# A change to a kernel

A Trainium2 kernel in Tile for eight cores. Each change is traced through the code before it is run; then its result is given, and at the end why.

## The inputs

From the reference program:

~~~python
kernel_name = 'mk_decoder_preln_d1_seqx_r8_8033e1'
~~~

The reference program's inputs, by name, type and shape, before any split over the cores:

~~~text
x: bfloat16 [8, 256, 128]
ctx_1024: bfloat16 [8, 1601, 128]
fside_BxS2_0: bfloat16 [8, 1601]
L0_attn_WQ_w: bfloat16 [128, 128]
L0_attn_WQ_b: bfloat16 [128]
L0_attn_WK_w: bfloat16 [128, 128]
L0_attn_WK_b: bfloat16 [128]
L0_attn_WV_w: bfloat16 [128, 128]
L0_attn_WV_b: bfloat16 [128]
L0_attn_Wo_w: bfloat16 [128, 128]
L0_attn_Wo_b: bfloat16 [128]
L0_xattn_wq: bfloat16 [128, 128]
L0_xattn_bq: bfloat16 [128]
L0_xattn_wk: bfloat16 [128, 128]
L0_xattn_bk: bfloat16 [128]
L0_xattn_wv: bfloat16 [128, 128]
L0_xattn_bv: bfloat16 [128]
L0_xattn_wo: bfloat16 [128, 128]
L0_xattn_bo: bfloat16 [128]
L0_ffn_gate_w: bfloat16 [8, 128]
L0_ffn_w_gate: bfloat16 [8, 128, 256]
L0_ffn_w_up: bfloat16 [8, 128, 256]
L0_ffn_w_down: bfloat16 [8, 256, 128]
~~~

## The kernel

This version passes the check below.

~~~python
import numpy as np
import ml_dtypes
from concourse import mybir, bass
BF = mybir.dt.bfloat16
F16 = mybir.dt.float16
F32 = mybir.dt.float32
ENG = mybir.EngineType
ALU = mybir.AluOpType
ACT = mybir.ActivationFunctionType
SCALE = float(1.0 / np.sqrt(8.0))
SHIFT = 24.0
NEG = -60000.0
B8 = ("core_a", "core_b", "hbm")
def input_shard_spec():
    return {
        "x": (B8, None, None),
        "ctx_1024": (B8, None, None),
        "fside_BxS2_0": (B8, None),
    }
def _tables():
    d = np.arange(128)
    j = d % 8
    perm = np.zeros((128, 128), np.float32)
    for e in range(128):
        if e % 8 < 4:
            perm[e + 4, e] = -1.0
        else:
            perm[e - 4, e] = 1.0
    eye = np.eye(128, dtype=np.float32)
    freq = 1.0 / 10000.0 ** (2.0 * np.arange(4) / 8.0)
    ang = freq[j % 4][:, None] * np.arange(256)[None, :]
    rowm = (d // 32)[:, None] == np.arange(4)[None, :]
    f32 = np.concatenate([np.cos(ang), np.sin(ang), rowm], 1).astype(np.float32)
    mask = np.where(d[:, None] > d[None, :], NEG, 0.0)
    hm = ((d // 8) % 4)[:, None, None] == np.arange(4)[None, :, None]
    hm = np.broadcast_to(hm, (128, 4, 128)).reshape(128, 512)
    hind = (d // 8)[:, None] == np.arange(16)[None, :]
    bm = d[:, None] == np.arange(16)[None, :]
    f16 = np.concatenate([eye, perm, mask, hm, hind, bm], 1).astype(np.float16)
    return f32, f16, eye.astype(ml_dtypes.bfloat16)
def kernel(tc, ins, outs):
    nc = tc.nc
    out = outs[0]
    V, S, T, G = nc.vector, nc.scalar, nc.tensor, nc.gpsimd
    t32, t16, tbf = _tables()
    d32 = nc.inline_tensor(t32, name="kt32")
    d16 = nc.inline_tensor(t16, name="kt16")
    dbf = nc.inline_tensor(tbf, name="ktbf")
    with (
        tc.sbuf_pool(name="const", bufs=1) as cp,
        tc.sbuf_pool(name="work", bufs=2) as wp,
        tc.sbuf_pool(name="pp", bufs=6) as pp,
        tc.psum_pool(name="ps", bufs=1) as ps,
    ):
        def big():
            return ps.tile([128, 1024], F32, name="big", tag="big", bufs=3)
        def small():
            return ps.tile([128, 512], F32, name="misc", tag="misc", bufs=1)
        def new_acc():
            return ps.tile([128, 512], F32, name="acc", tag="acc", bufs=1)
        ctxm = tc.manual_schedule(engines={ENG.PE, ENG.Activation, ENG.DVE, ENG.Pool, ENG.SP})
        ctxm.__enter__()
        def load(name, src, shape, eng=None, dt=BF):
            t = cp.tile(shape, dt, name=name)
            (eng or nc.sync).dma_start(out=t[:], in_=src)
            return t
        def row(n):
            return ins[n][:].rearrange("(o p) -> o p", o=1)
        def tl(name, shape, dt=F32):
            return cp.tile(shape, dt, name=name)
        tiny = tl("tiny", [128, 2])
        V.memset(tiny[:], 0.0)
        zt = tl("zt", [128, 512], F16)
        G.memset(zt[:], 0.0)
        nhalf = tl("nhalf", [128, 1])
        G.memset(nhalf[:], -0.5)
        S.activation(tiny[:, 1:2], tiny[:, 0:1], ACT.Exp)
        x_sb = tl("x_sb", [128, 2, 128], BF)
        xin = ins["x"][0].rearrange("(c p) d -> p c d", p=128)
        nc.sync.dma_start(out=x_sb[:, 0, :], in_=xin[:, 0, :])
        tb = tl("tb", [128, t16.shape[1]], F16)
        nc.sync.dma_start(out=tb[:, 0:256], in_=d16[:, 0:256])
        vecA = tl("vecA", [2, 128], BF)
        G.dma_start(out=vecA[0:1, :], in_=row("L0_attn_WQ_b"))
        G.dma_start(out=vecA[1:2, :], in_=row("L0_attn_WK_b"))
        WK = load("WK", ins["L0_attn_WK_w"][:, :], [128, 128])
        WQ = load("WQ", ins["L0_attn_WQ_w"][:, :], [128, 128])
        cs = load("cs", d32[:, :], [128, 516], dt=F32)
        nc.sync.dma_start(out=x_sb[:, 1, :], in_=xin[:, 1, :])
        nc.sync.dma_start(out=tb[:, 256:], in_=d16[:, 256:])
        WV = load("WV", ins["L0_attn_WV_w"][:, :], [128, 128])
        ctx = ins["ctx_1024"][0]
        ctxn = tl("ctxn", [128, 13, 128], BF)
        vecB = tl("vecB", [4, 128], BF)
        nc.sync.dma_start(out=ctxn[:, 0:12, :], in_=ctx[0:1536, :].rearrange("(p t) d -> p t d", t=12))
        for i, n in enumerate(["L0_attn_WV_b", "L0_xattn_bk"]):
            nc.sync.dma_start(out=vecB[i : i + 1, :], in_=row(n))
        Wo = load("Wo", ins["L0_attn_Wo_w"][:, :], [128, 128])
        IB = load("IB", dbf[:, :], [128, 128])
        wk = load("wk", ins["L0_xattn_wk"][:, :], [128, 128])
        for i, n in enumerate(["L0_xattn_bq", "L0_xattn_bv"]):
            nc.gpsimd.dma_start(out=vecB[2 + i : 3 + i, :], in_=row(n))
        ro1 = load("ro1", row("L0_attn_Wo_b"), [1, 128])
        wq = load("wq", ins["L0_xattn_wq"][:, :], [128, 128])
        wv = load("wv", ins["L0_xattn_wv"][:, :], [128, 128])
        wo = load("wo", ins["L0_xattn_wo"][:, :], [128, 128])
        ro2 = load("ro2", row("L0_xattn_bo"), [1, 128])
        nc.sync.dma_start(out=ctxn[0:65, 12, :], in_=ctx[1536:1601, :])
        gw = load("gw", ins["L0_ffn_gate_w"][:, :], [8, 128])
        wg = load("wg", ins["L0_ffn_w_gate"].rearrange("e d f -> d e f"), [128, 8, 256])
        wu = load("wu", ins["L0_ffn_w_up"].rearrange("e d f -> d e f"), [128, 8, 256])
        wd = load("wd", ins["L0_ffn_w_down"].rearrange("e (p t) d -> p e t d", t=2), [128, 8, 2, 128])
        I16, PERM, MASK = tb[:, 0:128], tb[:, 128:256], tb[:, 256:384]
        HM3 = tb[:, 384:896].rearrange("p (i q) -> p i q", i=4)
        HIND, BM = tb[:, 896:912], tb[:, 912:928]
        COS, SIN, ROWM = cs[:, 0:256], cs[:, 256:512], cs[:, 512:516]
        def warm(n, cols=512, tag=big):
            p = tag()
            for _ in range(n):
                T.matmul(out=p[:, 0:cols], lhsT=zt[:, 0:128], rhs=zt[:, 0:cols], start=True, stop=True, skip_group_check=True)
        warm(5, tag=new_acc)
        wl = tl("wl", [128, 14], BF)
        fs = ins["fside_BxS2_0"]
        G.dma_start(out=wl[:, 0:12], in_=fs[0, 0:1536].rearrange("(p t) -> p t", t=12))
        G.dma_start(out=wl[0:64, 12:13], in_=fs[0, 1536:1600].rearrange("(p o) -> p o", o=1))
        etile = tl("etile", [128, 8])
        G.memset(etile[:], float(np.e))
        vself = tl("vself", [128, 2, 16, 10], F16)
        V.memset(vself[:, :, :, 8:10], 1.0)
        nshift = tl("nshift", [128, 1])
        V.memset(nshift[:], -SHIFT)
        ones = tl("ones", [128, 128], BF)
        V.memset(ones[:], 1.0)
        KP = tl("KP", [128, 2, 128], BF)
        K13 = tl("K13", [128, 128], BF)
        VP = tl("VP", [128, 8, 2, 9], BF)
        def ln_stats(src, tag):
            mv = wp.tile([128, 2], F32, name="mv" + tag, tag="mv", bufs=3)
            st = wp.tile([128, 6], F32, name="st" + tag, tag="st")
            V.bn_stats(out=st[:], in_=src)
            V.bn_aggr(out=mv[:], in_=st[:])
            r2 = wp.tile([128, 1], F32, name="r2" + tag, tag="r2", bufs=3)
            V.tensor_scalar(out=mv[:, 1:2], in0=mv[:, 1:2], scalar1=1e-5, scalar2=None, op0=ALU.add)
            G.tensor_tensor(out=r2[:], in0=mv[:, 1:2], in1=nhalf[:], op=ALU.pow)
            return mv, r2
        def ln_apply(src, mv, r2, tag):
            xn = wp.tile([128, 128], F16, name="xn" + tag, tag="xn")
            V.tensor_scalar(out=xn[:], in0=src, scalar1=mv[:, 0:1], scalar2=r2[:], op0=ALU.subtract, op1=ALU.mult)
            return xn
        def transpose_to(dst, src, eng=None):
            p = ps.tile([128, 128], F16, name="tp", tag="misc", bufs=1)
            T.transpose(out=p[:], in_=src, identity=I16)
            if eng is S:
                S.copy(out=dst, in_=p[:])
            else:
                V.tensor_copy(out=dst, in_=p[:])
        WT = tl("WT", [128, 640], BF)
        xnT = tl("xnT", [128, 256], F16)
        bqk = tl("bqk", [128, 2], BF)
        colB = tl("colB", [128, 4])
        ln = [None, None]
        ln[0] = ln_stats(x_sb[:, 0, :], "a0")
        wt = big()
        T.matmul(out=wt[:, 0:256], lhsT=WK[:], rhs=tb[:, 0:256], start=True, stop=True)
        T.matmul(out=wt[:, 256:512], lhsT=WQ[:], rhs=tb[:, 0:256], start=True, stop=True)
        S.copy(out=WT[:, 0:512], in_=wt[:, 0:512])
        m = small()
        T.matmul(out=m[:, 0:2], lhsT=vecA[0:2, :], rhs=I16[0:2, 0:2], start=True, stop=True)
        xn = [None, None]
        xn[0] = ln_apply(x_sb[:, 0, :], *ln[0], "a0")
        V.tensor_copy(out=bqk[:], in_=m[:, 0:2])
        ln[1] = ln_stats(x_sb[:, 1, :], "a1")
        prs = [None, None]
        def qkv_T(c):
            transpose_to(xnT[:, c * 128 : (c + 1) * 128], xn[c][:])
        def qkv_bias(c):
            pr = prs[c] = big()
            for i, (mat, b) in enumerate([(I16, 1), (I16, 0), (PERM, 1), (PERM, 0)]):
                o = (i // 2) * 512 + (i % 2) * 128
                T.matmul(out=pr[:, o : o + 128], lhsT=mat, rhs=bqk[:, b : b + 1].to_broadcast([128, 128]), start=i % 2 == 0, stop=False, skip_group_check=True)
        def qkv_proj(c):
            pr = prs[c]
            cc = slice(c * 128, (c + 1) * 128)
            for i, w in enumerate([0, 2, 1, 3]):
                o = (i // 2) * 512 + (i % 2) * 128
                T.matmul(out=pr[:, o : o + 128], lhsT=WT[:, w * 128 : (w + 1) * 128], rhs=xnT[:, cc], start=False, stop=True, skip_group_check=True)
        rope = tl("rope", [128, 2, 2, 128], F16)
        Qc = [tl(f"qc{c}", [128, 4, 128], F16) for c in range(2)]
        def qkv_rope(c):
            cc = slice(c * 128, (c + 1) * 128)
            pr = prs[c]
            ta = wp.tile([128, 2, 128], F32, name="ta")
            tb2 = wp.tile([128, 2, 128], F32, name="tb2")
            cb = COS[:, cc].unsqueeze(1).to_broadcast([128, 2, 128])
            sb = SIN[:, cc].unsqueeze(1).to_broadcast([128, 2, 128])
            V.tensor_tensor(out=ta[:], in0=pr[:, 0:256].rearrange("p (i q) -> p i q", i=2), in1=cb, op=ALU.mult)
            V.tensor_tensor(out=tb2[:], in0=pr[:, 512:768].rearrange("p (i q) -> p i q", i=2), in1=sb, op=ALU.mult)
            V.tensor_tensor(out=rope[:, c], in0=ta[:], in1=tb2[:], op=ALU.add)
            V.tensor_tensor(out=Qc[c][:], in0=rope[:, c, 1, :].unsqueeze(1).to_broadcast([128, 4, 128]), in1=HM3, op=ALU.mult)
        def qkv_v(c):
            vp = small()
            T.matmul(out=vp[:, 0:128], lhsT=xnT[:, c * 128 : (c + 1) * 128], rhs=WT[:, 512:640], start=True, stop=True)
            S.copy(out=vself[:, c, :, 0:8], in_=vp[:, 0:128].rearrange("p (h j) -> p h j", h=16))
        def s_mask(sc):
            for u in range(2):
                T.matmul(out=sc[:, u * 512 : (u + 1) * 512], lhsT=I16, rhs=MASK.unsqueeze(1).to_broadcast([128, 4, 128]), start=True, stop=False)
        def s_scores(sc, c, kt, half):
            for u in range(2):
                r = slice(64 * half + 32 * u, 64 * half + 32 * u + 32)
                T.matmul(out=sc[:, u * 512 : (u + 1) * 512], lhsT=rope[r, kt, 0, :], rhs=Qc[c][r].rearrange("p i q -> p (i q)"), start=kt != c, stop=True)
        def s_exp(sc):
            P = pp.tile([128, 1024], BF, name="P", tag="P")
            S.activation(P[:], sc[:], ACT.Exp, scale=SCALE, bias=nshift[:])
            return P
        def s_av(acc, P, kt, half, first):
            for hh in range(8):
                h = half * 8 + hh
                T.matmul(out=acc[:, h * 10 : h * 10 + 10], lhsT=P[:, hh * 128 : (hh + 1) * 128], rhs=vself[:, kt, h, :], start=first and hh == 0, stop=True, skip_group_check=True)
        xb = tl("xb", [128, 2, 128])
        bo2 = tl("bo2", [128, 128])
        WoT = tl("WoT", [128, 128], BF)
        x1 = tl("x1", [128, 2, 128])
        x2 = tl("x2", [128, 2, 128])
        xb2 = tl("xb2", [128, 2, 128])
        yc = [tl(f"y{c}", [128, 128], BF) for c in range(2)]
        every = [tl(f"every{c}", [128, 8, 128], BF) for c in range(2)]
        def exchange(c):
            with tc.collective(replica_groups=[list(range(8))], shared_outs=[every[c][:]], sems=1) as cc:
                (recv,) = cc.sems
                cc.remote_dma_broadcast_einops(every[c][:], yc[c][:], remote_sem=recv, repeat="R p f -> S p R f")
                cc.wait_inc(recv, 16, acquire=[every[c][:]])
            nc.sync.dma_start(out=out[:, c * 128 : (c + 1) * 128, :].rearrange("r p f -> p r f"), in_=every[c][:])
        QX = [tl(f"qx{c}", [128, 4, 128], F16) for c in range(2)]
        QU = [tl(f"qu{c}", [128, 128], F16) for c in range(2)]
        okt = tl("okt", [128, 4, 2, 16])
        def fin(acc, w, base, wT, dst, tag, k):
            st = {}
            def f1():
                r = wp.tile([128, 16], F32, name="rc" + tag, tag="rc")
                a3 = acc[:, 0 : 16 * w].rearrange("p (h j) -> p h j", h=16)
                V.reciprocal(out=r[:], in_=a3[:, :, 8])
                at = st["at"] = wp.tile([128, 16, 8], F16, name="at" + tag, tag="at")
                V.tensor_tensor(out=at[:], in0=a3[:, :, 0:8], in1=r[:].unsqueeze(2).to_broadcast([128, 16, 8]), op=ALU.mult)
                st["r"] = r
            def f2():
                st["aT"] = wp.tile([128, 128], F16, name="aT" + tag, tag="aT")
                transpose_to(st["aT"][:], st["at"][:].rearrange("p h j -> p (h j)"))
            def f3():
                o = small()
                T.matmul(out=o[:, 0:128], lhsT=st["aT"][:], rhs=wT, start=True, stop=True)
                V.tensor_tensor(out=dst, in0=base, in1=o[:, 0:128], op=ALU.add)
            return [f1, f2, f3]
        def to_q(c):
            st = {}
            def q1():
                st["ln"] = ln_stats(x1[:, c, :], f"b{c}")
            def q2():
                st["xn"] = ln_apply(x1[:, c, :], *st["ln"], f"b{c}")
            def xb_():
                G.tensor_tensor(out=xb2[:, c, :], in0=x1[:, c, :], in1=bo2[:], op=ALU.add)
            def q3():
                st["xT"] = wp.tile([128, 128], F16, name="x1T", tag="x1T")
                transpose_to(st["xT"][:], st["xn"][:])
            def q4():
                q = small()
                T.matmul(out=q[:, 0:128], lhsT=wq[:], rhs=st["xT"][:], start=True, stop=True)
                V.tensor_scalar(out=QU[c][:], in0=q[:, 0:128], scalar1=colB[:, 2:3], scalar2=None, op0=ALU.add)
                V.tensor_tensor(out=QX[c][:], in0=QU[c][:].unsqueeze(1).to_broadcast([128, 4, 128]), in1=HM3, op=ALU.mult)
            return [q1, q2, q3, q4, xb_]
        ctxT = tl("ctxT", [128, 14, 128], BF)
        KTr = tl("KTr", [128, 14, 128], BF)
        KTM = tl("KTM", [128, 4, 1536], BF)
        VX = tl("VX", [128, 12, 16, 9], BF)
        V13 = tl("V13", [128, 16, 9], BF)
        wf = tl("wf", [128, 14])
        gwT = tl("gwT", [128, 8], BF)
        def kv(b, ev=None, tag="misc"):
            cT = ctxT[:, b * 4 : b * 4 + 4, :].rearrange("p t k -> p (t k)")
            kr = KTr[:, b * 4 : b * 4 + 4, :].rearrange("p t k -> p (t k)")
            def k1():
                p = ps.tile([128, 4, 128], BF, name="ctp", tag=tag, bufs=1)
                for t in range(4):
                    T.transpose(out=p[:, t, :], in_=ctxn[:, b * 4 + t, :], identity=IB[:])
                V.tensor_copy(out=ctxT[:, b * 4 : b * 4 + 4, :], in_=p[:])
            def k2():
                p = ps.tile([128, 512], F32, name="kvp", tag=tag, bufs=1)
                T.matmul(out=p[:], lhsT=wk[:], rhs=cT, start=True, stop=True)
                if ev is S:
                    S.activation(kr, p[:], ACT.Identity, bias=colB[:, 1:2])
                else:
                    V.tensor_scalar(out=kr, in0=p[:], scalar1=colB[:, 1:2], scalar2=None, op0=ALU.add)
            def km(g, eng):
                def f():
                    o = KTM[:, g, b * 512 : (b + 1) * 512]
                    if eng is V:
                        V.tensor_scalar(out=o, in0=kr, scalar1=ROWM[:, g : g + 1], scalar2=None, op0=ALU.mult)
                    else:
                        G.tensor_scalar(out=o, in0=kr, scalar1=ROWM[:, g : g + 1], scalar2=1.0, op0=ALU.mult, op1=ALU.mult)
                return f
            def k3():
                p = ps.tile([128, 512], F32, name="kvp", tag=tag, bufs=1)
                for t in range(4):
                    T.matmul(out=p[:, t * 128 : (t + 1) * 128], lhsT=ctxT[:, b * 4 + t, :], rhs=wv[:], start=True, stop=True, skip_group_check=True)
                V.tensor_tensor(
                    out=VX[:, b * 4 : b * 4 + 4, :, 0:8], in0=p[:].rearrange("p (t h j) -> p t h j", t=4, h=16),
                    in1=wf[:, b * 4 : b * 4 + 4].unsqueeze(2).unsqueeze(3).to_broadcast([128, 4, 16, 8]), op=ALU.mult,
                )
            return k1, k2, km, k3
        def kv_tail():
            st = {}
            def t1():
                p = ps.tile([128, 128], BF, name="ctp2", tag="misc", bufs=1)
                T.transpose(out=p[:, 0:65], in_=ctxn[0:65, 12, :], identity=IB[0:65, 0:65])
                V.tensor_copy(out=ctxT[:, 12, :].rearrange("p (s k) -> p s k", s=2), in_=p[:, 0:64].unsqueeze(1).to_broadcast([128, 2, 64]))
                V.tensor_copy(out=ctxT[:, 13, :], in_=p[:, 64:65].to_broadcast([128, 128]))
            def t2():
                p = small()
                T.matmul(out=p[:, 0:65], lhsT=wk[:], rhs=ctxT[:, 12:14, :].rearrange("p t k -> p (t k)")[:, 64:129], start=True, stop=True)
                V.tensor_scalar(out=KTr[:, 12, 0:65], in0=p[:, 0:65], scalar1=colB[:, 1:2], scalar2=None, op0=ALU.add)
                for pr_ in range(2):
                    for s_ in range(2):
                        g = pr_ + 2 * s_
                        G.tensor_copy(out=KP[32 * g : 32 * g + 32, pr_, 64 * s_ : 64 * s_ + 64], in_=KTr[32 * g : 32 * g + 32, 12, 0:64])
                V.tensor_scalar(out=K13[:, 0:16], in0=HIND, scalar1=KTr[:, 12, 64:65], scalar2=None, op0=ALU.mult)
            def t3():
                p = small()
                for t in (12, 13):
                    T.matmul(out=p[:, (t - 12) * 128 : (t - 11) * 128], lhsT=ctxT[:, t, :], rhs=wv[:], start=True, stop=True, skip_group_check=True)
                T.matmul(out=p[:, 256:264], lhsT=gw[:], rhs=I16[0:8, 0:8], start=True, stop=True, skip_group_check=True)
                p3 = p[:, 0:256].rearrange("p (t h j) -> p t h j", t=2, h=16)
                V.tensor_scalar(out=VP[0:64, :, 0, 0:8], in0=p3[0:64, 0, 0:8, :], scalar1=wf[0:64, 12:13], scalar2=None, op0=ALU.mult)
                V.tensor_scalar(out=VP[64:128, :, 1, 0:8], in0=p3[64:128, 0, 8:16, :], scalar1=wf[64:128, 12:13], scalar2=None, op0=ALU.mult)
                V.scalar_tensor_tensor(out=V13[:, :, 0:8], in0=p3[:, 1, :, :], scalar=wf[:, 13:14], in1=BM.unsqueeze(2).to_broadcast([128, 16, 8]), op0=ALU.mult, op1=ALU.mult)
                V.tensor_copy(out=gwT[:], in_=p[:, 256:264])
            return [t1, t2, t3]
        G.dma_start(out=wl[64:128, 12:13], in_=fs[0, 1536:1600].rearrange("(p o) -> p o", o=1))
        G.dma_start(out=wl[:, 13:14], in_=fs[0:1, 1600:1601].to_broadcast([128, 1]))
        G.memset(KP[:], 0.0)
        G.memset(K13[:], 0.0)
        G.memset(VP[:], 0.0)
        def rope_a(c):
            cc = slice(c * 128, (c + 1) * 128)
            ta = wp.tile([128, 2, 128], F32, name="ta")
            V.tensor_tensor(out=ta[:], in0=prs[c][:, 0:256].rearrange("p (i q) -> p i q", i=2), in1=COS[:, cc].unsqueeze(1).to_broadcast([128, 2, 128]), op=ALU.mult)
            return ta
        def rope_b(c, ta):
            cc = slice(c * 128, (c + 1) * 128)
            tb2 = wp.tile([128, 2, 128], F32, name="tb2")
            V.tensor_tensor(out=tb2[:], in0=prs[c][:, 512:768].rearrange("p (i q) -> p i q", i=2), in1=SIN[:, cc].unsqueeze(1).to_broadcast([128, 2, 128]), op=ALU.mult)
            return tb2
        def rope_c(c, ta, tb2):
            V.tensor_tensor(out=rope[:, c], in0=ta[:], in1=tb2[:], op=ALU.add)
            V.tensor_tensor(out=Qc[c][:], in0=rope[:, c, 1, :].unsqueeze(1).to_broadcast([128, 4, 128]), in1=HM3, op=ALU.mult)
        def rope_a(c):
            cc = slice(c * 128, (c + 1) * 128)
            ta = wp.tile([128, 2, 128], F32, name="ta")
            V.tensor_tensor(out=ta[:], in0=prs[c][:, 0:256].rearrange("p (i q) -> p i q", i=2), in1=COS[:, cc].unsqueeze(1).to_broadcast([128, 2, 128]), op=ALU.mult)
            return ta
        def rope_b(c):
            cc = slice(c * 128, (c + 1) * 128)
            tb2 = wp.tile([128, 2, 128], F32, name="tb2")
            V.tensor_tensor(out=tb2[:], in0=prs[c][:, 512:768].rearrange("p (i q) -> p i q", i=2), in1=SIN[:, cc].unsqueeze(1).to_broadcast([128, 2, 128]), op=ALU.mult)
            return tb2
        def rope_c(c, ta, tb2):
            V.tensor_tensor(out=rope[:, c], in0=ta[:], in1=tb2[:], op=ALU.add)
        def rope_d(c):
            V.tensor_tensor(out=Qc[c][:], in0=rope[:, c, 1, :].unsqueeze(1).to_broadcast([128, 4, 128]), in1=HM3, op=ALU.mult)
        def vproj(c, eng):
            vp = small()
            T.matmul(out=vp[:, 0:128], lhsT=xnT[:, c * 128 : (c + 1) * 128], rhs=WT[:, 512:640], start=True, stop=True)
            eng(out=vself[:, c, :, 0:8], in_=vp[:, 0:128].rearrange("p (h j) -> p h j", h=16))
        warm(8, 128, tag=new_acc)
        qkv_T(0)
        qkv_bias(0)
        qkv_proj(0)
        xn[1] = ln_apply(x_sb[:, 1, :], *ln[1], "a1")
        ta0 = rope_a(0)
        T.matmul(out=wt[:, 512:640], lhsT=WV[:], rhs=I16, start=True, stop=True, skip_group_check=True)
        S.copy(out=WT[:, 512:640], in_=wt[:, 512:640])
        sc0 = [big(), big()]
        s_mask(sc0[0])
        vproj(0, S.copy)
        s_mask(sc0[1])
        qkv_T_ps = ps.tile([128, 128], F16, name="tp", tag="misc", bufs=1)
        T.transpose(out=qkv_T_ps[:], in_=xn[1][:], identity=I16)
        tb0 = rope_b(0)
        rope_c(0, ta0, tb0)
        rope_d(0)
        V.tensor_copy(out=xnT[:, 128:256], in_=qkv_T_ps[:])
        for h in range(2):
            s_scores(sc0[h], 0, 0, h)
        P0 = [s_exp(sc0[h]) for h in range(2)]
        qkv_bias(1)
        qkv_proj(1)
        m = small()
        T.matmul(out=m[:, 0:4], lhsT=vecB[0:4, :], rhs=I16[0:4, 0:4], start=True, stop=True)
        ta1 = rope_a(1)
        tb1 = rope_b(1)
        V.tensor_copy(out=colB[:], in_=m[:, 0:4])
        bvr = tl("bvr", [128, 2, 128], BF)
        G.tensor_tensor(out=bvr[:, 0, :], in0=ones[:], in1=colB[:, 0:1].to_broadcast([128, 128]), op=ALU.mult)
        G.tensor_tensor(out=bvr[:, 1, :], in0=ones[:], in1=colB[:, 3:4].to_broadcast([128, 128]), op=ALU.mult)
        rope_c(1, ta1, tb1)
        m = small()
        T.matmul(out=m[:, 0:128], lhsT=Wo[:], rhs=I16, start=True, stop=True)
        V.tensor_copy(out=WoT[:], in_=m[:, 0:128])
        rope_d(1)
        acc = new_acc()
        s1 = [(0, 0), (0, 1), (1, 0), (1, 1)]
        sc1 = [None] * 4
        P1 = [None] * 4
        def sc_alloc(i):
            sc1[i] = big()
            if s1[i][0] == 1:
                s_mask(sc1[i])
        def sc_emit(i):
            kt, h = s1[i]
            s_scores(sc1[i], 1, kt, h)
        kb0 = kv(0, S, "acc")
        sc_alloc(0)
        sc_alloc(2)
        s_av(acc, P0[0], 0, 0, True)
        m = small()
        T.matmul(out=m[:, 0:128], lhsT=ones[0:1, :], rhs=ro1[:], start=True, stop=False)
        T.matmul(out=m[:, 0:128], lhsT=bvr[:, 0, :], rhs=WoT[:], start=False, stop=True)
        s_av(acc, P0[1], 0, 1, False)
        sc_emit(0)
        P1[0] = s_exp(sc1[0])
        f0 = fin(acc, 10, xb[:, 0, :], WoT[:], x1[:, 0, :], "s0", 0)
        f0[0]()
        V.tensor_tensor(out=xb[:], in0=x_sb[:], in1=m[:, 0:128].unsqueeze(1).to_broadcast([128, 2, 128]), op=ALU.add)
        V.tensor_scalar(out=wf[:], in0=wl[:], scalar1=1e-20, scalar2=None, op0=ALU.add)
        G.tensor_copy(out=VX[:, :, :, 8], in_=wf[:, 0:12].unsqueeze(2).to_broadcast([128, 12, 16]))
        sc_alloc(1)
        sc_emit(1)
        P1[1] = s_exp(sc1[1])
        f0[1]()
        kb0[0]()
        sc_emit(2)
        f0[2]()
        kb0[1]()
        P1[2] = s_exp(sc1[2])
        q0 = to_q(0)
        q0[0]()
        sc_alloc(3)
        sc_emit(3)
        P1[3] = s_exp(sc1[3])
        kb0[2](2, G)()
        kb0[2](3, G)()
        q0[1]()
        kb0[2](0, V)()
        q0[2]()
        kb0[2](1, V)()
        q0[3]()
        kb0[3]()
        def late_av():
            vproj(1, V.tensor_copy)
            acc = new_acc()
            for i, (kt, h) in enumerate(s1):
                s_av(acc, P1[i], kt, h, i == 0)
            late_av.f1 = fin(acc, 10, xb[:, 1, :], WoT[:], x1[:, 1, :], "s1", 1)
        def bo2_():
            m = small()
            T.matmul(out=m[:, 0:128], lhsT=ones[0:1, :], rhs=ro2[:], start=True, stop=False)
            T.matmul(out=m[:, 0:128], lhsT=bvr[:, 1, :], rhs=wo[:], start=False, stop=True)
            V.tensor_copy(out=bo2[:], in_=m[:, 0:128])
            q0[4]()
            G.tensor_copy(out=VP[0:64, :, 0, 8], in_=wf[0:64, 12:13].to_broadcast([64, 8]))
            G.tensor_copy(out=VP[64:128, :, 1, 8], in_=wf[64:128, 12:13].to_broadcast([64, 8]))
            V.tensor_scalar(out=V13[:, :, 8], in0=BM, scalar1=wf[:, 13:14], scalar2=None, op0=ALU.mult)
        accs = [None, None]
        a_first = [True, True]
        def grp_scores(c, lhs):
            q = QX[c][:].rearrange("p i q -> p (i q)")
            sc = big()
            for u in range(2):
                T.matmul(out=sc[:, u * 512 : (u + 1) * 512], lhsT=lhs[u], rhs=q, start=True, stop=True)
            return sc
        def item(c, kind, t=0, half=0):
            if kind == "g":
                lhs = [KTM[:, 2 * half + u, t * 128 : (t + 1) * 128] for u in range(2)]
            else:
                lhs = [KP[:, 0, :], KP[:, 1, :]]
            return (c, kind, t, half, lhs)
        def av(it, P):
            c, kind, t, half, _ = it
            if accs[c] is None:
                accs[c] = new_acc()
            acc = accs[c]
            if kind == "g":
                for hh in range(8):
                    h = half * 8 + hh
                    T.matmul(out=acc[:, h * 9 : h * 9 + 9], lhsT=P[:, hh * 128 : (hh + 1) * 128], rhs=VX[:, t, h, :], start=a_first[c], stop=True, skip_group_check=True)
                    a_first[c] = False
            else:
                a4 = acc[:, 0:144].rearrange("p (s h j) -> p h s j", s=2, h=8)
                for h in range(8):
                    T.matmul(out=a4[:, h, :, :], lhsT=P[:, h * 128 : (h + 1) * 128], rhs=VP[:, h, :, :], start=False, stop=True, skip_group_check=True)
        def odd(c):
            def f():
                odd.sc = small()
                T.matmul(out=odd.sc[:, 0:128], lhsT=K13[:], rhs=QU[c][:], start=True, stop=True)
            def f2():
                odd.P = wp.tile([128, 128], BF, name="P13", tag="P13")
                S.activation(odd.P[:], odd.sc[:, 0:128], ACT.Exp, scale=SCALE)
            def g():
                T.matmul(out=accs[c][:, 0:144], lhsT=odd.P[:], rhs=V13[:].rearrange("p h j -> p (h j)"), start=False, stop=True, skip_group_check=True)
            return [f, f2, g]
        def ffn_pieces(c, last):
            st = {}
            def prep1():
                st["ln"] = ln_stats(x2[:, c, :], f"c{c}")
            def prep2():
                st["xn"] = ln_apply(x2[:, c, :], *st["ln"], f"c{c}")
            def prep3():
                xT = st["xT"] = wp.tile([128, 128], F16, name="x3T", tag="x3T")
                transpose_to(xT[:], st["xn"][:])
                st["hT"] = wp.tile([128, 16, 128], BF, name="hT", tag="hT")
                st["th"] = {}
                st["gu"] = {}
            def route1():
                p = small()
                T.matmul(out=p[:, 0:8], lhsT=st["xT"][:], rhs=gwT[:], start=True, stop=True)
                lg = st["lg"] = wp.tile([128, 8], F32, name="lg", tag="lg")
                V.tensor_copy(out=lg[:], in_=p[:, 0:8])
                m8 = st["m8"] = wp.tile([128, 8], F32, name="m8", tag="m8")
                V.max(out=m8[:], in_=lg[:])
                z = wp.tile([128, 8], F32, name="z", tag="z")
                V.tensor_scalar(out=z[:], in0=lg[:], scalar1=m8[:, 0:1], scalar2=None, op0=ALU.subtract)
                st["z"] = z
                if last:
                    ex = st["ex"] = wp.tile([128, 8], F32, name="ex", tag="ex")
                    G.tensor_tensor(out=ex[:], in0=etile[:], in1=z[:], op=ALU.pow)
            def route1b():
                ex = st["ex"] = wp.tile([128, 8], F32, name="ex", tag="ex")
                S.activation(ex[:], st["z"][:], ACT.Exp)
            def route2():
                Z = wp.tile([128, 1], F32, name="Z", tag="Z")
                V.reduce_sum(out=Z[:], in_=st["ex"][:], axis=mybir.AxisListType.X)
                cw = st["cw"] = wp.tile([128, 8], F32, name="cw", tag="cw")
                sm = wp.tile([128, 1], F32, name="sm", tag="sm")
                V.scalar_tensor_tensor(out=cw[:], in0=st["lg"][:], scalar=st["m8"][:, 1:2], in1=st["ex"][:], op0=ALU.is_ge, op1=ALU.mult, accum_out=sm[:])
                V.scalar_tensor_tensor(out=sm[:], in0=Z[:], scalar=1e-20, in1=sm[:], op0=ALU.mult, op1=ALU.add)
                rs = wp.tile([128, 1], F32, name="rs", tag="rs")
                V.reciprocal(out=rs[:], in_=sm[:])
                V.tensor_scalar(out=cw[:], in0=cw[:], scalar1=rs[:], scalar2=1.0 if last else 0.5, op0=ALU.mult, op1=ALU.mult)
            def mm2(p):
                def f():
                    gu = st["gu"][p] = small()
                    for part, w in enumerate((wg, wu)):
                        for fh in range(2):
                            o = part * 256 + fh * 128
                            T.matmul(out=gu[:, o : o + 128], lhsT=w[:, p, fh::2], rhs=st["xT"][:], start=True, stop=True, skip_group_check=True)
                return f
            def act2(p):
                def f():
                    th = st["th"][p] = wp.tile([128, 256], F32, name="th2", tag="th2", bufs=2)
                    S.activation(th[:], st["gu"][p][:, 0:256], ACT.Tanh, scale=0.5)
                return f
            def mul2(p):
                def f():
                    th, gu = st["th"][p], st["gu"][p]
                    V.scalar_tensor_tensor(out=th[:], in0=th[:], scalar=1.0, in1=gu[:, 0:256], op0=ALU.add, op1=ALU.mult)
                    V.tensor_tensor(out=st["hT"][:, p * 2 : p * 2 + 2, :].rearrange("p k q -> p (k q)"), in0=th[:], in1=gu[:, 256:512], op=ALU.mult)
                return f
            def gmm(qd):
                def f():
                    if qd < 3:
                        t_ = big()
                        st["g", qd], st["u", qd] = t_[:, 0:512], t_[:, 512:1024]
                    else:
                        st["g", qd], st["u", qd] = new_acc()[:], small()[:]
                    for w, o_ in ((wg, st["g", qd]), (wu, st["u", qd])):
                        for k in range(4):
                            e, fh = (qd * 4 + k) // 2, k % 2
                            T.matmul(out=o_[:, k * 128 : (k + 1) * 128], lhsT=w[:, e, fh::2], rhs=st["xT"][:], start=True, stop=True, skip_group_check=True)
                return f
            def act(qd):
                def f():
                    th = st["th"][qd] = wp.tile([128, 512], F32, name="th", tag="th", bufs=4)
                    S.activation(th[:], st["g", qd], ACT.Silu)
                return f
            def mul(qd):
                def f():
                    V.tensor_tensor(
                        out=st["hT"][:, qd * 4 : qd * 4 + 4, :].rearrange("p k q -> p (k q)"), in0=st["th"][qd][:],
                        in1=st["u", qd], op=ALU.mult,
                    )
                return f
            def down(qd, tailq=False):
                def f():
                    yo = big() if tailq or last else small()
                    for e2 in range(2):
                        e = qd * 2 + e2
                        for fh in range(2):
                            T.matmul(out=yo[:, e2 * 128 : (e2 + 1) * 128], lhsT=st["hT"][:, e * 2 + fh, :], rhs=wd[:, e, fh, :], start=fh == 0, stop=fh == 1, skip_group_check=True)
                    st["yo", qd] = yo
                return f
            def comb(qd):
                def f():
                    yo = st["yo", qd]
                    for e2 in range(2):
                        e = qd * 2 + e2
                        cur = st.get(("c", e2), x2[:, c, :] if e2 == 0 else None)
                        dst = wp.tile([128, 128], F32, name="ya", tag=f"ya{e2}")[:]
                        if cur is None:
                            V.tensor_scalar(out=dst, in0=yo[:, e2 * 128 : (e2 + 1) * 128], scalar1=st["cw"][:, e : e + 1], scalar2=None, op0=ALU.mult)
                        else:
                            V.scalar_tensor_tensor(out=dst, in0=yo[:, e2 * 128 : (e2 + 1) * 128], scalar=st["cw"][:, e : e + 1], in1=cur, op0=ALU.mult, op1=ALU.add)
                        st["c", e2] = dst
                    if qd == 3:
                        V.tensor_tensor(out=yc[c][:], in0=st["c", 0], in1=st["c", 1], op=ALU.add)
                return f
            def scal(qd):
                def f():
                    for e2 in range(2):
                        t_ = st["sc", qd * 2 + e2] = wp.tile([128, 128], BF, name="ys", tag="ys", bufs=4)
                        S.activation(t_[:], st["yo", qd][:, e2 * 128 : (e2 + 1) * 128], ACT.Copy, scale=st["cw"][:, qd * 2 + e2 : qd * 2 + e2 + 1])
                return f
            def accu(qd):
                def f():
                    if qd == 2:
                        st["ysum"] = small()
                    for e2 in range(2):
                        T.matmul(out=st["ysum"][:, 0:128], lhsT=IB[:], rhs=st["sc", qd * 2 + e2][:], start=qd == 2 and e2 == 0, stop=qd == 3 and e2 == 1)
                return f
            def fin_y():
                t_ = wp.tile([128, 128], F32, name="yz", tag="yz")
                V.tensor_tensor(out=t_[:], in0=st["c", 0], in1=st["c", 1], op=ALU.add)
                V.tensor_tensor(out=yc[c][:], in0=t_[:], in1=st["ysum"][:, 0:128], op=ALU.add)
            return dict(prep1=prep1, prep2=prep2, prep3=prep3, route1=route1, route1b=route1b, route2=route2, mm2=mm2, act2=act2, mul2=mul2, gmm=gmm, act=act, mul=mul, down=down, comb=comb, scal=scal, accu=accu, fin_y=fin_y)
        def seq(*fs_):
            def f():
                for g in fs_:
                    g()
            return f
        items = []
        hooks = {}
        for c in range(2):
            base = len(items)
            its = [item(c, "g", t, h) for t in range(12) for h in range(2)]
            its.insert(20, item(c, "p"))
            items += its
            o = odd(c)
            at_ = base + (21, 2)[c]
            hooks.setdefault(at_, []).append(o[0])
            hooks.setdefault(at_ + 1, []).append(o[1])
            hooks.setdefault(at_ + 2, []).append(o[2])
        def hook(i, *f):
            hooks.setdefault(i, []).extend(f)
        q1 = to_q(1)
        kb1, kb2 = kv(1), kv(2)
        hook(0)
        hook(1, q1[0])
        hook(2, kb1[0], q1[1])
        hook(3, kb1[1], kb1[2](0, V), kb1[2](1, V), kb1[2](2, G), kb1[2](3, G))
        hook(4, kb1[3])
        hook(5, q1[2])
        hook(6, q1[3])
        hook(7, bo2_, q1[4])
        hook(9, kb2[0])
        hook(10, kb2[1], kb2[2](0, V), kb2[2](1, V), kb2[2](2, G), kb2[2](3, G))
        hook(11, kb2[3])
        for i, f in enumerate(kv_tail()):
            hook(13 + i, f)
        n = len(items)
        B = n // 2
        F0 = ffn_pieces(0, False)
        def x0fin():
            x0 = fin(accs[0], 9, xb2[:, 0, :], wo[:], x2[:, 0, :], "x0", 2)
            hook(B, x0[1])
            hook(B + 1, x0[2], F0["prep1"])
            hook(B + 2, F0["prep2"])
            x0[0]()
        hook(B - 1, x0fin)
        hook(B + 3, F0["prep3"])
        hook(B + 4, F0["route1"])
        hook(B + 5, F0["route1b"])
        late = []
        b = B + 5
        for qd in range(4):
            for pp_ in range(2):
                p = 2 * qd + pp_
                hook(b, F0["mm2"](p))
                hook(b + 1, F0["act2"](p), F0["mul2"](p))
                b += 2
            if qd == 0:
                hook(b, F0["route2"])
            if b < n - 1:
                hook(b, F0["down"](qd), F0["comb"](qd))
                b += 1
            else:
                late.append(qd)
        scs = {}
        scs[0] = grp_scores(0, items[0][4])
        scs[1] = grp_scores(0, items[1][4])
        late_av()
        f1 = late_av.f1
        f1[0]()
        hooks[0].insert(0, f1[1])
        hooks[1].insert(0, f1[2])
        for i in range(n):
            it = items[i]
            P = pp.tile([128, 1024], BF, name="P", tag="P")
            S.activation(P[:], scs.pop(i)[:], ACT.Exp, scale=SCALE)
            if i + 2 < n:
                scs[i + 2] = grp_scores(items[i + 2][0], items[i + 2][4])
            av(it, P)
            for f in hooks.get(i, []):
                f()
        xf = fin(accs[1], 9, xb2[:, 1, :], wo[:], x2[:, 1, :], "x1", 3)
        S.activation(tiny[:, 1:2], tiny[:, 0:1], ACT.Silu)
        F1 = ffn_pieces(1, True)
        xf[0]()
        for qd in late:
            F0["down"](qd, True)()
        xf[1]()
        warm(6, 128)
        xf[2]()
        warm(24, 128)
        F1["prep1"]()
        for qd in late:
            F0["comb"](qd)()
        F1["prep2"]()
        F1["prep3"]()
        warm(6, 128)
        exchange(0)
        gmm, act, mul, down, comb, scal, accu = (F1[k] for k in ("gmm", "act", "mul", "down", "comb", "scal", "accu"))
        gmm(0)()
        F1["route1"]()
        act(0)()
        gmm(1)()
        act(1)()
        mul(0)()
        gmm(2)()
        act(2)()
        mul(1)()
        gmm(3)()
        act(3)()
        mul(2)()
        down(0)()
        down(1)()
        F1["route2"]()
        mul(3)()
        down(2)()
        comb(0)()
        scal(2)()
        accu(2)()
        down(3)()
        comb(1)()
        scal(3)()
        accu(3)()
        F1["fin_y"]()
        exchange(1)
        ctxm.__exit__(None, None, None)
~~~

## The check

Each version is built for the chip and then run in the instruction-level simulator with its race detector on. The run must end, and the outputs must be finite and agree with the reference within bounds. A version can fail by a data race, a semaphore race, a deadlock, NaN or inf, wrong values, a read of memory that it has not written, or a refusal by the build. The simulator fills memory that was never written with NaN and refuses most reads of bytes that still belong to an earlier tile. Tile gives a tile its slot at its first write; tiles of one tag take their slots in the order in which the code first writes them, while other ready work may be reordered; a deadlock over slots is found when the kernel is built. The race detector takes semaphore waits and drains, with what follows from them, as order. Queue order serves between TensorE's matmuls and transposes, except in the row-tile case below; on another engine it does not order a compute instruction's write after an earlier compute instruction's read, whatever the distance. It also counts as data races, when nothing orders them, two engines on one PSUM bank and 32-partition quadrant, reads included; two matmuls from different row tiles of one tiling mode into one bank and quadrant; and two Pool instructions in which different Q7 cores both read or both write the same 16 partitions, the cores being counted from each operand's start partition. A wait on an engine's compute instruction covers its earlier compute instructions. Most reads of SBUF or PSUM bytes last written under another tensor's name are refused, padding included.

## Change 1, to the kernel above

~~~diff
--- before.py
+++ after.py
@@ -232,16 +232,17 @@
             nc.sync.dma_start(out=out[:, c * 128 : (c + 1) * 128, :].rearrange("r p f -> p r f"), in_=every[c][:])
         QX = [tl(f"qx{c}", [128, 4, 128], F16) for c in range(2)]
         QU = [tl(f"qu{c}", [128, 128], F16) for c in range(2)]
-        okt = tl("okt", [128, 4, 2, 16])
-        def fin(acc, w, base, wT, dst, tag, k):
-            st = {}
+        okt = tl("okt", [128, 4, 2, 16], BF)
+        def fin(acc, w, base, wT, dst, tag, k, at=None):
+            st = {"at": at}
             def f1():
                 r = wp.tile([128, 16], F32, name="rc" + tag, tag="rc")
                 a3 = acc[:, 0 : 16 * w].rearrange("p (h j) -> p h j", h=16)
                 V.reciprocal(out=r[:], in_=a3[:, :, 8])
                 at = st["at"] = wp.tile([128, 16, 8], F16, name="at" + tag, tag="at")
                 V.tensor_tensor(out=at[:], in0=a3[:, :, 0:8], in1=r[:].unsqueeze(2).to_broadcast([128, 16, 8]), op=ALU.mult)
-                st["r"] = r
+                G.tensor_scalar(out=okt[:, k, 0, :], in0=r[:], scalar1=1e-30, scalar2=1.0, op0=ALU.is_ge, op1=ALU.mult)
+                G.tensor_scalar(out=okt[:, k, 1, :], in0=r[:], scalar1=1e30, scalar2=1.0, op0=ALU.is_le, op1=ALU.mult)
             def f2():
                 st["aT"] = wp.tile([128, 128], F16, name="aT" + tag, tag="aT")
                 transpose_to(st["aT"][:], st["at"][:].rearrange("p h j -> p (h j)"))
@@ -677,7 +678,7 @@
         hook(B + 4, F0["route1"])
         hook(B + 5, F0["route1b"])
         late = []
-        b = B + 5
+        b = B + 4
         for qd in range(4):
             for pp_ in range(2):
                 p = 2 * qd + pp_
@@ -708,19 +709,118 @@
             av(it, P)
             for f in hooks.get(i, []):
                 f()
+        def slow_path():
+            sp = {}
+            def t(name, shape, dt=F32):
+                return wp.tile(shape, dt, name=name, tag=name, bufs=1)
+            i32_ = t("zi32", [128, 128])
+            V.tensor_copy(out=i32_[:], in_=I16)
+            lw = t("zlw", [128, 14])
+            S.activation(lw[:], wf[:], ACT.Ln)
+            V.tensor_copy(out=lw[64:65, 12:13], in_=lw[64:65, 13:14])
+            p = small()
+            T.matmul(out=p[0:14, 0:128], lhsT=lw[:], rhs=i32_[:], start=True, stop=True)
+            lwT = t("zlwT", [14, 128])
+            V.tensor_scalar(out=lwT[:], in0=p[0:14, 0:128], scalar1=1.0 / SCALE, scalar2=None, op0=ALU.mult)
+            DW = t("zDW", [14, 14, 128])
+            V.tensor_tensor(out=DW[:], in0=lwT[:].unsqueeze(1).to_broadcast([14, 14, 128]), in1=i32_[0:14, 0:14].unsqueeze(2).to_broadcast([14, 14, 128]), op=ALU.mult)
+            DWf = DW[:].rearrange("p t k -> p (t k)")
+            o32 = t("zo32", [14, 128])
+            V.memset(o32[:], 1.0)
+            KTf = KTr[:].rearrange("p t k -> p (t k)")
+            def softmax(sc, n):
+                mx = t("zmx", [128, 1])
+                V.reduce_max(out=mx[:], in_=sc, axis=mybir.AxisListType.X)
+                V.tensor_scalar(out=mx[:], in0=mx[:], scalar1=-SCALE, scalar2=None, op0=ALU.mult)
+                P = t("zP", [128, 1664], F16)
+                den = t("zden", [128, 1])
+                S.activation(P[:, 0:n], sc, ACT.Exp, scale=SCALE, bias=mx[:], accum_out=den[:])
+                V.reciprocal(out=den[:], in_=den[:])
+                return P, den
+            def pT(P, j, rows):
+                pt = ps.tile([128, 128], F16, name="tp", tag="misc", bufs=1)
+                T.transpose(out=pt[0:rows, :], in_=P[:, j * 128 : j * 128 + rows], identity=I16)
+                q = wp.tile([128, 128], F16, name="zPT", tag="zPT", bufs=2)
+                V.tensor_copy(out=q[0:rows, :], in_=pt[0:rows, :])
+                return q
+            for c in range(2):
+                at = t("zat", [128, 16, 8], F16)
+                with tc.For_i(0, 16, 1) as h:
+                    qh = t("zqh", [128, 128], F16)
+                    V.tensor_tensor(out=qh[:], in0=rope[:, c, 1, :], in1=HIND[:, bass.ds(h, 1)].to_broadcast([128, 128]), op=ALU.mult)
+                    sc = big()
+                    n = 128 * (c + 1)
+                    T.matmul(out=sc[:, c * 128 : n], lhsT=MASK, rhs=I16, start=True, stop=False, skip_group_check=True)
+                    for j in range(c + 1):
+                        T.matmul(out=sc[:, j * 128 : (j + 1) * 128], lhsT=qh[:], rhs=rope[:, j, 0, :], start=False, stop=True, skip_group_check=True)
+                    P, den = softmax(sc[:, 0:n], n)
+                    o = new_acc()
+                    for j in range(c + 1):
+                        q = pT(P, j, 128)
+                        T.matmul(out=o[:, 0:8], lhsT=q[:], rhs=vself[:, j, bass.ds(h, 1), 0:8].rearrange("p o j -> p (o j)"), start=j == 0, stop=j == c)
+                    V.tensor_scalar(out=at[:, bass.ds(h, 1), :].rearrange("p o j -> p (o j)"), in0=o[:, 0:8], scalar1=den[:], scalar2=None, op0=ALU.mult)
+                for f in fin(None, 10, xb[:, c, :], WoT[:], x1[:, c, :], f"y{c}", 0, at)[1:]:
+                    f()
+                for f in to_q(c):
+                    f()
+                at = t("zat", [128, 16, 8], F16)
+                with tc.For_i(0, 16, 1) as h:
+                    qh = t("zqh", [128, 128], F16)
+                    V.tensor_tensor(out=qh[:], in0=QU[c][:], in1=HIND[:, bass.ds(h, 1)].to_broadcast([128, 128]), op=ALU.mult)
+                    sl = t("zs", [128, 1601])
+                    for j in range(4):
+                        a, b = j * 512, min(1601, j * 512 + 512)
+                        sc = small()
+                        T.matmul(out=sc[:, 0 : b - a], lhsT=qh[:], rhs=KTf[:, a:b], start=True, stop=False)
+                        T.matmul(out=sc[:, 0 : b - a], lhsT=o32[:], rhs=DWf[:, a:b], start=False, stop=True)
+                        V.tensor_copy(out=sl[:, a:b], in_=sc[:, 0 : b - a])
+                    P, den = softmax(sl[:], 1601)
+                    o = new_acc()
+                    for j in range(13):
+                        r = 128 if j < 12 else 65
+                        q = pT(P, j, r)
+                        T.matmul(out=o[:, 0:128], lhsT=q[0:r, :], rhs=ctxn[0:r, j, :], start=j == 0, stop=j == 12)
+                    g = t("zg", [128, 128], F16)
+                    V.tensor_scalar(out=g[:], in0=o[:, 0:128], scalar1=den[:], scalar2=None, op0=ALU.mult)
+                    gT = t("zgT", [128, 128], F16)
+                    transpose_to(gT[:], g[:])
+                    p = small()
+                    T.matmul(out=p[:, 0:8], lhsT=gT[:], rhs=wv[:, bass.ds(h * 8, 8)], start=True, stop=True)
+                    V.tensor_copy(out=at[:, bass.ds(h, 1), :].rearrange("p o j -> p (o j)"), in_=p[:, 0:8])
+                for f in fin(None, 9, xb2[:, c, :], wo[:], x2[:, c, :], f"z{c}", 0, at)[1:]:
+                    f()
+            F = ffn_pieces(0, True)
+            for k in ("prep1", "prep2", "prep3", "route1", "route2"):
+                F[k]()
+            for qd in range(4):
+                F["gmm"](qd)()
+                F["act"](qd)()
+                F["mul"](qd)()
+            for qd in range(4):
+                F["down"](qd)()
+                F["comb"](qd)()
         xf = fin(accs[1], 9, xb2[:, 1, :], wo[:], x2[:, 1, :], "x1", 3)
         S.activation(tiny[:, 1:2], tiny[:, 0:1], ACT.Silu)
         F1 = ffn_pieces(1, True)
         xf[0]()
         for qd in late:
             F0["down"](qd, True)()
+        pm = new_acc()
+        T.matmul(out=pm[0:1, 0:128], lhsT=ones[:, 0:1], rhs=okt[:].rearrange("p k o h -> p (k o h)"), start=True, stop=True)
+        fl = tl("fl", [1, 2])
+        fli = tl("fli", [1, 1], mybir.dt.int32)
         xf[1]()
         warm(6, 128)
+        V.tensor_reduce(out=fl[:, 0:1], in_=pm[0:1, 0:128], axis=mybir.AxisListType.X, op=ALU.min)
+        V.tensor_scalar(out=fli[:], in0=fl[:, 0:1], scalar1=127.5, scalar2=None, op0=ALU.is_lt)
         xf[2]()
-        warm(24, 128)
-        F1["prep1"]()
         for qd in late:
             F0["comb"](qd)()
+        v = nc.values_load(fli[0:1, 0:1], engines=[ENG.PE, ENG.Activation, ENG.DVE, ENG.Pool, ENG.SP], min_val=0, max_val=1)
+        with tc.If(v != 0, preferred_fallthrough_block=False):
+            slow_path()
+        F1["prep1"]()
+        warm(12, 128)
         F1["prep2"]()
         F1["prep3"]()
         warm(6, 128)
~~~

### Trace

1. Hunks in order.
- `okt` becomes BF [128, 4, 2, 16], and `fin` gains `at=None`. `f1` adds two Pool `tensor_scalar` writes into `okt[:, k, ...]` and drops `st["r"]`.
- `b = B + 5` becomes `b = B + 4`, which moves the F0 hooks and the tag `misc`.
- `slow_path` is added: tags `z*` in `wp`, PSUM tags `big`, `misc` and `acc`, and four traced `For_i` loops.
- The tail adds `pm = new_acc()`, `fl`, `fli`, a reduce, a compare, `values_load` and `tc.If`. `warm(24, 128)` becomes `warm(12, 128)` after `prep1`.

2. Is every byte of `okt` written before the `pm` matmul reads it? `fin` is called with `k` of 0 ("s0"), 1 ("s1"), 2 ("x0") and 3 ("x1"). All four `f1` run: `f0[0]()`, `f1[0]()`, `x0[0]()` inside `x0fin`, and `xf[0]()` just before `pm`. Each writes planes 0 and 1, 16 columns each, so 4·2·16 = 128 columns are complete. `slow_path` takes `[1:]` and never overwrites `okt`.

3. Are the Pool operands legal? `r` is an SBUF F32 tile and `okt` is SBUF BF, so Pool touches no PSUM. Both operands start at partition 0, so each Q7 core keeps its own 16 partitions. `rc` has two slots, and Tile orders a later V write to a reused slot after the Pool reads. That edge is a semaphore and does not rest on queue order.

4. Is the flag right? `ones[:, 0:1]` and `okt` are both BF; the product sums 128 values of 0 or 1, exact in F32, giving 128 when every partition passes. The minimum over 128 columns is compared with 127.5, so normal data give 0 in `fli`. The bounds are 1e-30 and 1e30. The self denominator carries exp(-24), so `r` sits near 1e10, well inside. For the cross part, `wf` has a floor of 1e-20 and the passing kernel divides by the same sum. The branch is then expected not to be taken. Inputs that would trip it are not printed.

5. `pm` in tag `acc` (one slot): is the previous holder finished? `accs[1]` is last written in the item loop and last read by `xf[0]`, which precedes `pm`. `pm` is read by `V.tensor_reduce`, and the next `acc` writer is in `slow_path` or `gmm(3)`, both later. Between them `xf[1]` uses `misc` and `warm(6, 128)` uses `big`. No cycle arises. The V read of the `pm` bank waits on the PE write, and no other engine touches that bank meanwhile.

6. Hook shift. `items` has 2·25 = 50 entries, so B = 25 and n - 1 = 49. First trip: `mm2(0)` at 29, `act2/mul2(0)` at 30, `mm2(1)` at 31, its act/mul at 32, then `route2`, `down(0)` and `comb(0)` at 33. Middle trip qd = 1: 34 to 37, down at 38. Trip qd = 2: 39 to 42, down at 43. Last trip: 44 to 47, and b = 48 < 49, so `down(3)` and `comb(3)` run at 48 and `late` is empty. Loops over `late` do nothing, and no `down` or `comb` is lost or doubled.

7. Does the single `misc` slot still alternate properly? At 27 `odd(1)`'s `o[0]` allocates; at 28 `o[1]` reads it before `prep3` transposes, since the odd hooks were registered first. At 29 come `o[2]`, `route1` (its `p` copied to `lg`), then `mm2(0)`'s `gu`. At 30 come `route1b`, `act2(0)` and `mul2(0)`; the last reads `gu`. Nothing allocates `misc` between 29 and 30. At 33 `down(0)` allocates `yo` and `comb(0)` reads it at once. `route1b` produces `ex` at 30, before `route2` at 33. `cw` exists before `comb(0)`. At 48 `yo` is freed before `xf[1]` needs the slot.

8. Is `yc[0]` complete for `exchange(0)`? `comb(3)` with qd == 3 writes it at item 48. In the slow branch `F["comb"](3)` rewrites it. Both come before `exchange(0)` in code.

9. `slow_path` must build even if skipped. Names: `bass` is imported, `small`, `big`, `new_acc` and `to_q` are in scope, and the `t` helper is local. Matmul dtype pairs: `lw` with `i32_` and `o32` with `DWf` are F32 with F32; `qh` F16 with `KTf` BF, and `q` F16 with `ctxn` BF, are 16-bit pairs as in `WK` with `tb`. Shapes: `p[0:14, 0:128]` from lhsT [128, 14]; `DWf` has 1792 columns, and the slices reach 1601. Last j = 3: a = 1536, b = 1601, 65 columns. Every output is within one 2 KiB bank, as the Trainium skill's PSUM page requires.

10. Transposes inside: `pT` writes F16 to an F16 PSUM tile from F16 `P`; the last j = 12 reads 1536 to 1601 of 1664, all written by the softmax. The dynamic slices `HIND[:, bass.ds(h, 1)]`, `wv[:, bass.ds(h * 8, 8)]` and `at[:, bass.ds(h, 1), :]` step along the free dimension only, which agrees with the skill's rule that partitions come from dim 0.

11. Can slots deadlock in the branch? `zat` has one slot; the second `t("zat")` is first written after `fin`'s transpose has read the first. `hT` has two slots: F0's is read out by item 48, then F and F1 follow. `big` has three: each `gmm` tile of F is released by its `mul`, and each `yo` by its `comb`. `pT` and `transpose_to` use `misc` only while no other `misc` tile is live: `sc` is copied to `sl` first. No circular wait appears.

12. Space: the `z` tiles add about 7.2 KiB (`zDW`), 6.4 KB (`zs`), 3.3 KB (`zP`) and small ones, some 20 KB. Even with the 12 KiB `KTM`, 12 KiB of weights, 12 KiB `P` and the `th` and `hT` rings, the total stays far below about 208 KiB.

13. Skipped branch: does anything after it read a tile written only inside? Later reads are of `x2`, `xb2` and `yc`, all written on the main path too. `F1` allocates its own tiles. The `z` tiles are not read outside.

14. What remains open is how the builder treats `tc.If` and `For_i` under `manual_schedule`, `preferred_fallthrough_block`, and a tile such as `zat` whose first write is in a loop and whose read comes after it. No verdict is drawn from them.

15. Forecast: no printed line yields a race, a lost value or an illegal operand. The riskiest new access is the `pm` read of `okt`; the four `fin` calls with k from 0 to 3 close it. The remaining risk is a build refusal or slot trouble around the conditional block. A pass is the likelier result.

Verdict before the run: it passes the check (chance of passing: 69 in 100).

### Result

The version passed the check.

## Why change 1 passed

A near version deadlocked:

~~~text
concourse.bass_interp.DeadlockException: Deadlock detected!
Tile tp_1369 (needed by I-1370, InstMatmult from kernel.py::152) is waiting for a slot of tag 'misc' of pool 'ps' (bufs=1); all of that tag's slots are held by misc_1364.
If the tiles on a line above must be live at the same time, raise bufs= for their tag or give some of them another tag.
Core 0, ins I-1371, InstTensorCopy from kernel.py::156 deadlocked waiting for instruction I-1370, InstMatmult from kernel.py::152 to complete in instruction I-1371
Core 0, ins I-1373, InstMatmult from kernel.py::120 deadlocked waiting for instruction I-1370, InstMatmult from kernel.py::152 to start in instruction I-1373
[cut]
~~~

From that version to this one:

~~~diff
--- before.py
+++ after.py
@@ -679,5 +679,5 @@
         hook(B + 5, F0["route1b"])
         late = []
-        b = B + 5
+        b = B + 4
         for qd in range(4):
             for pp_ in range(2):
@@ -806,5 +806,5 @@
         for qd in late:
             F0["down"](qd, True)()
-        pm = small()
+        pm = new_acc()
         T.matmul(out=pm[0:1, 0:128], lhsT=ones[:, 0:1], rhs=okt[:].rearrange("p k o h -> p (k o h)"), start=True, stop=True)
         fl = tl("fl", [1, 2])
~~~

The place most easily broken is the slot that `pm` holds between its matmul and `V.tensor_reduce`, because `xf[1]()` stands between them. `xf[1]` runs `transpose_to`, which writes a tile `tp` of tag `misc` (bufs=1), then a `V.tensor_copy` out of it.

In the near version `pm = small()` took that same slot. The transpose I-1370 waited for `misc_1364`, which is `pm`: of the `small()` tiles written before it, no other still has a reader behind that transpose's copy. The copy I-1371 waited for I-1370, and `pm` would be freed only by `V.tensor_reduce`, which comes after that copy on the vector engine in the manually scheduled order. The matmul I-1373, likely `warm`, also waited.

`pm = new_acc()` breaks the cycle. The earlier `acc` holder, `accs[1]`, has its last reads in `xf[0]()`, before `pm`. Between `pm`'s write and the reduce the only PSUM tags allocated are `misc` (`xf[1]`) and `big` (`warm(6, 128)`). The next `acc` writers, in `slow_path` or `gmm(3)`, come after the reduce.

The other hunk, `b = B + 4`, moves F0's hooks from `mm2(0)` on one item earlier, which empties `late`. With B + 5, `late` would be [3], whose `down(3, True)` takes `big`, not `misc`. It does not bear on the deadlock.

The rule that with bufs=1 a tag's slot must be freed before the next first write comes from the check's text and the message.

On a chip. No chip run of this version is shown, and a pass in the simulator leaves that open.

The trace in hindsight. The forecast was right. Step 5 decided it: `accs[1]` is finished by `xf[0]`, and "Between them `xf[1]` uses `misc` and `warm(6, 128)` uses `big`". That is exactly the separation the near version lacked, though the step did not spell out what `misc` would have done. Recounted: 50 items, B = 25, downs at 33, 38, 43 and 48, `late` empty, 128 flag columns, 1792 `DWf` columns. Three details are off, and none changes the verdict. In step 4, `r` near 1e10 fits only rows with few keys: e^24 is about 2.6e10, and up to 256 keys with scores near 0 bring `r` down to about 1e8, still inside the bounds. In step 12, `zDW` is 14·128·4 = 7168 bytes, which is 7 KiB and not 7.2 KiB. In step 13, `xb2` is not read after the branch, since its last read on the main path is in `xf[2]`.

The pass settles that the build accepts `tc.If` and the traced `For_i` loops. Whether the branch was entered is not printed, so step 4's 0 stays an expectation, and the pass does not show that the values `slow_path` would give are right.

To carry over. When a new PSUM tile is written early and read late, list every allocation of its tag between the two under manual scheduling: with bufs=1, any such allocation whose reader precedes the late read on the same engine closes a cycle.
